# A change to a kernel

A Trainium2 kernel in raw Bass. Each change is traced through the code before it is run; then its result is given, and at the end why.

## The inputs

From the reference program:

~~~python
kernel_name = 'mk_perceiver_d1_seqx_r4_4e488f'
~~~

The reference program's inputs, by name, type and shape:

~~~text
x: float32 [64, 32, 256]
ctx_768: float32 [64, 257, 192]
mask_BxS_bf1: bool [64, 32]
mask_BxS2_bf1: bool [64, 257]
L0_xattn_Wq: float32 [256, 128]
L0_xattn_Wk: float32 [192, 128]
L0_xattn_Wv: float32 [192, 256]
L0_xattn_W_film_in: float32 [256, 512]
L0_xattn_b_film_in: float32 [512]
L0_xattn_W_film_out: float32 [256, 512]
L0_xattn_b_film_out: float32 [512]
L0_xattn_g_norm_in: float32 [256]
L0_xattn_b_norm_in: float32 [256]
L0_xattn_g_norm_out: float32 [256]
L0_xattn_b_norm_out: float32 [256]
L0_xattn_g_ffn: float32 [256]
L0_xattn_b_ffn: float32 [256]
L0_xattn_W1: float32 [256, 1024]
L0_xattn_b1: float32 [1024]
L0_xattn_W2: float32 [1024, 256]
L0_xattn_b2: float32 [256]
L0_xattn_log_dt: float32 [256]
L0_xattn_A_re: float32 [256, 64]
L0_xattn_A_im: float32 [256, 64]
L0_xattn_C_re: float32 [256, 64]
L0_xattn_C_im: float32 [256, 64]
L0_xattn_D_skip: float32 [256]
L0_xattn_mod_gate: float32 []
L0_attn_wq: float32 [256, 256]
L0_attn_wk: float32 [256, 256]
L0_attn_wv: float32 [256, 256]
L0_attn_wo: float32 [256, 256]
L0_ffn_w1: float32 [8, 256, 128]
L0_ffn_b1: float32 [8, 128]
L0_ffn_w2: float32 [8, 128, 256]
L0_ffn_b2: float32 [8, 256]
L0_ffn_centroids: float32 [8, 256]
L0_ffn_w_route: float32 [8, 256]
~~~

## The kernel

This version passes the check below. Parts that the changes do not touch are left out, as marked.

~~~python
from contextlib import ExitStack
import numpy as np
import concourse.bass as bass
from concourse import mybir
from concourse.alu_op_type import AluOpType as ALU
F32 = mybir.dt.float32
I32 = mybir.dt.int32
U8 = mybir.dt.uint8
BF16 = mybir.dt.bfloat16
ACT = mybir.ActivationFunctionType
AXX = mybir.AxisListType.X
ET = mybir.EngineType
NB, T, D = 64, 32, 256
G, DV = 257, 192
# ... lines 15 to 17 left out
BT = 128 // T
# ... lines 19 to 32 left out
class Tile:
    def __init__(self, n):
        self.n, self.p = n, n % 2
    def count(self, per, more):
        v = per * self.n + more
        return v if v > 0 else None
    def half(self, per, more):
        v = per * (self.n // 2) + more
        return v if v > 0 else None
def wait(eng, sem, value):
    if value is not None:
        eng.wait_ge(sem, value)
def build(nc, d, out):
    with ExitStack() as ctx:
# ... lines 47 to 52 left out
        mask_dram = nc.dram_tensor("mask_scratch", [NT, BT * G], BF16, kind="Internal").ap()
        any_dram = nc.dram_tensor("any_scratch", [NB, 1], F32, kind="Internal").ap()
        x_all = sb("x_all", [128, NT, D])
        head = sb("head", [128, 128 + T + 2 * 128 + DV])
        ident = head[:, 0:128]
# ... lines 58 to 72 left out
        gin, bin_, gout, bout, b2 = (rows5[:, k, :] for k in range(5))
        rep = sb("rep", [128, BT, 128])
        film1 = sb("film1", [128, 4 * D])
        film2 = sb("film2", [65, 4 * D])
# ... lines 77 to 91 left out
        ctx_n = [sb(f"ctx_n{i}", [128, BT, 2, DV]) for i in range(2)]
        ctx_l = [sb(f"ctx_l{i}", [128, DV]) for i in range(2)]
        ctx_t1 = [sb(f"ctx_t1_{i}", [128, BT, G]) for i in range(2)]
        ctx_t2 = [sb(f"ctx_t2_{i}", [128, BT // 2, G]) for i in range(2)]
        mask_t = [sb(f"mask_t{i}", [128, G], BF16) for i in range(2)]
# ... lines 97 to 117 left out
        work = sb("work", [128, BT, G])
        expo = sb("expo", [128, BT, G])
        prob = sb("prob", [128, BT, G])
        am = sb("am", [128, G])
# ... lines 122 to 127 left out
        wsel = sb("wsel", [128, BT, T])
        amT = sb("amT", [128, 2, 128])
        z = sb("z", [128, DV])
        zT1 = sb("zT1", [128, 128])
        zT2 = sb("zT2", [65, 128])
# ... lines 133 to 194 left out
        film_t = sb("film_t", [128, D])
        awqk = e_w1[:, 0, :].rearrange("p (a b) -> p a b", a=2)
        wvT = e_w1[:, 1, 0:2 * DV + 2].rearrange("p (a b) -> p a b", a=2)
# ... lines 198 to 201 left out
        vm8 = sb("vm8", [NB, G], U8)
        valid = prob[0:NB, 1, :]
        vm = sb("vm", [NB, G], BF16)
# ... lines 205 to 208 left out
        S = [SS[:, 0, :], SS[:, 1, :]]
        BB = ctx.enter_context(nc.psum_tensor("BB", [128, 2, 512], F32))
        PC = ctx.enter_context(nc.psum_tensor("PC", [128, 2, 512], F32))
        B0, B1, PA, C0 = BB[:, 0, :], BB[:, 1, :], PC[:, 0, :], PC[:, 1, :]
        D0, D1 = pb("D0"), pb("D1")
        names = ("ld_w ld_film ld_k ld_cent ld_head ld_vm ld_any ld_a ld_c scratch_out fills chain_v chain_g a_sq a_rec ca w8_v pw_g ld_rows scratch_any any_v "
                 "bnx_done rsx_done setup_dt setup_ang setup_exp setup_red setup_sin setup_prod kt_mm kt_sb kf_mm kf_sb "
                 "film_mm film_a film_g ld_w2 qkw_mm qkw_sb cent_ss cent_n cent_t route_a setup_v "
                 "wqc_mm wqc_v rep_mm srs_v xln_g qT_mm qT_a qk_mm qk_a sc_mm mr1_v nmax_v exp_a prob_v rsum_v wsel_g am_mm am_a amT_mm amT_a z_mm z_v zT_mm zT_a "
                 "fin_mm xf_v fwd_mm had_v inv_mm y_a y_mm xt_v st0_v rs0_g xtb_g hn_v hT_mm hT_a w1a_mm w1b_mm ga_a gb_a h2_mm xt2_v st1_v rs1_g "
# ... lines 219 to 224 left out
        ld_cn = [sem("ld_cn0"), sem("ld_cn1")]
        ld_xT = [sem("ld_xT0"), sem("ld_xT1")]
        st_out = [sem("st_out0"), sem("st_out1")]
        LD_CENT, LD_K, LD_FILM, LD_ROWS, LD_W, LD_W2, N_CTX, N_CN = 16 * 3, 16 * 2, 16 * 4, 16 * 2, 16 * 5, 16 * 3, 16 * 4, 16 * 2
        def tiles(first):
            return [Tile(first - k) if 0 <= first - k < NT else None for k in range(4)]
# ... lines 231 to 238 left out
        def _(sp):
# ... lines 240 to 248 left out
            def rest(a):
                at = ld_cn[a.p]
                sp.dma_start(ctx_n[a.p][:, :, :, :], d["ctx_n"][a.n]).then_inc(at, 16)
                sp.dma_start(ctx_l[a.p][:, :], d["ctx_l"][a.n]).then_inc(at, 16)
            def tokens(k):
                sp.dma_start(x_all[:, 4 * k:4 * k + 4, :], d["x"][:, 4 * k:4 * k + 4, :]).then_inc(ld_x[k], 16)
# ... lines 255 to 257 left out
            def step(a, dd):
                if a:
                    if a.n + 1 < NT:
                        queries(Tile(a.n + 1))
                    wait(sp, s["z_v"], a.count(1, -1))
# ... lines 263 to 272 left out
            tokens(0)
# ... lines 274 to 306 left out
            for k in range(1, 4):
                tokens(k)
# ... lines 309 to 318 left out
        def _(pool):
            ts, tt = nc.gpsimd.tensor_scalar, nc.gpsimd.tensor_tensor
            count = [0]
            def link(ins):
                ins.then_inc(s["chain_g"], 1)
                count[0] += 1
                pool.wait_ge(s["chain_g"], count[0])
            def refined(y, t, h, link):
                link(ts(t, y, y, h, ALU.mult, ALU.mult))
                return ts(y, t, 1.5, y, ALU.add, ALU.mult)
            def root_wide(w, y, h, t, n):
                link(ts(h, w, -0.5, None, ALU.mult))
                link(tt(y, w, mhalf[0:n, 0:w.shape[1]], ALU.pow))
                link(tt(t, y, y, ALU.mult))
                link(tt(t, t, h, ALU.mult))
                link(ts(t, t, 1.5, None, ALU.add))
                return tt(y, y, t, ALU.mult)
# ... lines 336 to 358 left out
            filled(zT2[64:65, :], 1.0)
# ... lines 360 to 362 left out
            def squared(x, y, to, last):
# ... lines 364 to 366 left out
                tt(o1, yy, pairs(xr), ALU.mult)
                link(tt(o2, yy, pairs(xi), ALU.mult))
                tt(zz[:, 0, :], o1[:, 0, :], o2[:, 1, :], ALU.subtract)
                ins = tt(zz[:, 1, :], o1[:, 1, :], o2[:, 0, :], ALU.add)
# ... lines 371 to 376 left out
            ts(vm[:, :], valid, MASKED, -MASKED, ALU.mult, ALU.add).then_inc(s["setup_v"], 1)
            are, aim = a3[:, 0, :], a3[:, 1, :]
            pool.wait_ge(s["ld_a"], 16)
            link(tt(a_abs[:, :, :], a3[:, 0:2, :], a3[:, 0:2, :], ALU.mult))
            tt(a_abs[:, 0, :], a_abs[:, 0, :], a_abs[:, 1, :], ALU.add).then_inc(s["a_sq"], 1)
            def roots(first, last):
                n = last - first
                v, y = var_x[:, :, first:last], rs_x[:, :, first:last]
                h, t, m = (b[:, 0:2 * n].rearrange("p (a b) -> p a b", a=2) for b in (nw_h, nw_t, mhalf))
                link(ts(v[:, 0, :], mean_x[:, first:last, 1], EPS, None, ALU.add))
                link(ts(v[:, 1, :], mean_x[:, first:last, 1], 1.0 + EPS, EPS * EPS, ALU.mult, ALU.add))
                ts(h, v, -0.5, None, ALU.mult)
                link(tt(y, v, m, ALU.pow))
                link(tt(t, y, y, ALU.mult))
                link(tt(t, t, h, ALU.mult))
                link(ts(t, t, 1.5, None, ALU.add))
                tt(y, y, t, ALU.mult).then_inc(s["rsx_done"], 1)
# ... lines 394 to 398 left out
            tt(o1, c2[:, :, :], pairs(are), ALU.mult)
            link(tt(o2, c2[:, :, :], pairs(aim), ALU.mult))
            link(tt(ca[:, 0, :], o1[:, 0, :], o2[:, 1, :], ALU.add))
            link(tt(ca[:, 1, :], o1[:, 1, :], o2[:, 0, :], ALU.subtract))
            tt(ca[:, :, :], ca[:, :, :], pairs(a_abs[:, 0, :]), ALU.mult).then_inc(s["ca"], 1)
            pool.wait_ge(s["w8_v"], 1)
            squared(8, 8, 9, False)
            squared(8, 9, 10, True)
            norm_inputs(Tile(0))
            pool.wait_ge(s["ld_cent"], LD_CENT)
            pool.wait_ge(s["ld_any"], 16)
# ... lines 410 to 425 stand in the diff
                link(root_wide(cent_s[:, :], cent_r[:, :], nw_h[0:NE, 0:1], nw_t[0:NE, 0:1], NE))
                link(ts(cent_r[:, :], cent_r[:, :], 1e12, None, ALU.min))
                ts(cent[:, :], cent[:, :], cent_r[:, :], None, ALU.mult).then_inc(s["cent_n"], 1)
            def links(name, tile, n):
                k = [0]
                def link(ins):
                    ins.then_inc(chains[name], 1)
                    k[0] += 1
                    wait(pool, chains[name], tile.count(n, k[0]))
                return link
            def norm(k, tile):
# ... lines 437 to 440 left out
                ts(h, v, EPS, -0.5, ALU.add, ALU.mult)
                link(ts(w, v, EPS, None, ALU.add))
                link(tt(rstd[k][:, 0:1], w, mhalf[:, 0:1], ALU.pow))
                refined(rstd[k][:, 0:1], t, h, link).then_inc(s[f"rs{k}_g"], 1)
            def length(tile):
# ... lines 446 to 451 left out
                link(tt(y, v, mhalf[:, 0:1], ALU.pow))
# ... lines 453 to 455 left out
            def result(t):
                wait(pool, s["acc_v"], t.count(NE + 1, NE + 1))
                wait(pool, st_out[t.p], t.half(16, 0))
                nc.gpsimd.tensor_tensor(out_sb[t.p][:, :], acc[0][:, :], acc[1][:, :], ALU.add).then_inc(s["fin_g"], 1)
            def step(a, b, c, dd):
                following = next_tile(a)
                def weights(t, q):
                    wait(pool, chains["tm"], t.count(1, 1))
                    wait(pool, s["rsum_v"], t.count(2, q + 1))
# ... lines 465 to 474 stand in the diff
                    nc.gpsimd.tensor_copy(tm_tile[:, :], text_m[:, a.n * BT:a.n * BT + BT]).then_inc(chains["tm"], 1)
                if dd and dd.n > 0:
                    result(Tile(dd.n - 1))
                if c:
                    wait(pool, s["x1_v"], c.count(1, 0))
                    nc.gpsimd.tensor_tensor(xb_c[:, :], x_all[:, c.n, :], bout[:, :], ALU.add).then_inc(s["xb_g"], 1)
                    norm(1, c)
                    norm(2, c)
                if following and a.n > 0:
                    norm_inputs(following)
# ... lines 485 to 487 left out
                if b:
                    norm(0, b)
                    wait(pool, s["hT_mm"], b.count(1, 1))
                    nc.gpsimd.tensor_tensor(xt_b[:, :], xt[:, :], b2[:, :], ALU.add).then_inc(s["xtb_g"], 1)
# ... lines 492 to 503 left out
        def _(act):
            A = nc.scalar.activation
            def copy(dst, src, done):
                A(dst, src, ACT.Copy).then_inc(s[done], 1)
            def gelus(dst, half, bank, bias, mm, done, tile):
                wait(act, s[mm], tile.count(1, 1))
                for k in range(4 * half, 4 * half + 4):
                    ins = A(dst[:, k, :], bank[:, 128 * (k % 4):128 * (k % 4) + 128], ACT.Gelu, bias=bias[:, k:k + 1])
                ins.then_inc(s[done], 1)
            def query(a):
                wait(act, s["qT_mm"], a.count(1, 1))
                copy(qT[:, :], PA[:, D:D + 128], "qT_a")
            def keyed(a, low=BB, first=D):
                wait(act, s["qk_mm"], a.count(1, 1))
                wait(act, s["sc_mm"], a.count(4, -4))
                for h, banks, shift in ((2, PC, 0), (0, low, first)):
                    if banks is BB:
                        wait(act, s["had_v"], a.count(2, -3))
                    for dst, at, n in ((qk1[a.p], 0, BT), (qk2[a.p], 128, BT // 2)):
# ... lines 523 to 528 stand in the diff
                    A(expo[:, 2 * q + k, :], S[k][:, 0:G], ACT.Exp, bias=nmax[:, 2 * q + k:2 * q + k + 1], scale=srs[:, a.n, 2 * q + k:2 * q + k + 1]).then_inc(s["exp_a"], 1)
            def step(a, b, c, dd):
                one = lambda t: t.count(1, 1)
                following = next_tile(a)
                if dd:
                    wait(act, s["xT3_mm"], one(dd))
# ... lines 535 to 545 stand in the diff
                if a and a.n > 1:
                    exps(a, 0)
# ... lines 548 to 557 stand in the diff
                    copy(kern_t[:, 1, :], D1[:, 0:D], "kt_sb")
                    exps(a, 0)
                    act.wait_ge(s["kf_mm"], 1)
                    copy(kern_f[:, :], D1[0:NF, D:2 * D], "kf_sb")
                if dd:
                    gelus(act2, 0, D1, e_b1, "e1a_mm", "g2a_a", dd)
                    wait(act, s["gT_mm"], one(dd))
                    copy(gateT[0:NE, :], PA[0:NE, 0:128], "gT_a")
                    gelus(act2, 1, D0, e_b1, "e1b_mm", "g2b_a", dd)
                if following:
                    keyed(following)
                if a:
                    exps(a, 1)
                if c:
                    wait(act, s["xT2_mm"], one(c))
                    copy(xT2[:, :], C0[:, 0:D], "xT2_a")
                if b:
                    wait(act, s["inv_mm"], one(b))
                    copy(yb[:, :], B0[:, D:2 * D], "y_a")
                if c:
                    wait(act, s["v_mm"], one(c))
                    A(xmT[:, :], C0[:, D:2 * D], ACT.Copy)
                    copy(v_c[:, :], C0[:, 0:D], "v_a")
                    wait(act, s["nmaxc_v"], one(c))
                    A(p_c[:, :], C0[:, D:D + T], ACT.Exp, bias=nmax_c[:, :], accum_out=sum_c[:, :]).then_inc(s["pc_a"], 1)
                if next_tile(following):
                    query(next_tile(following))
                if b:
                    A(ahead[:, :], b1[:, 0:1], ACT.Gelu)
                if c:
                    wait(act, s["r_mm"], one(c))
                    A(r_c[:, :, :, :].rearrange("p j b t -> p b j t"), C0[:, D:2 * D].rearrange("p (b j t) -> p b j t", b=BT, j=2), ACT.Copy).then_inc(s["r_a"], 1)
                if b:
                    wait(act, s["hT_mm"], one(b))
                    for k in range(2):
                        ins = A(hT[:, 128 * k:128 * k + 128], B0[:, 128 * k:128 * k + 128], ACT.Identity, bias=bffn[:, k:k + 1], scale=gffn[:, k:k + 1])
# ... lines 594 to 596 left out
                if b:
                    gelus(act1, 1, B0, b1, "w1b_mm", "gb_a", b)
            act.wait_ge(s["ld_a"], 16)
            A(a3[:, 2, :], a3[:, 2, :], ACT.Exp).then_inc(s["setup_dt"], 1)
            act.wait_ge(s["setup_ang"], 1)
            A(ang[:, 18, 0:128], s4a[:, 0, :], ACT.Exp).then_inc(s["setup_exp"], 1)
            act.wait_ge(s["setup_red"], 1)
            act.wait_ge(s["fills"], 2)
            A(ang[:, 19, 0:128], ang[:, 17, 0:128], ACT.Sin, bias=half_pi[:, :])
            A(ang[:, 19, 128:256], ang[:, 17, 128:256], ACT.Sin).then_inc(s["setup_sin"], 1)
            first = Tile(0)
            query(first)
            keyed(first, SS, 0)
            exps(first, 0)
            exps(first, 1)
            act.wait_ge(s["ld_k"], LD_K)
            for f, bank, edge in ((0, B0, D0), (1, B1, D1)):
                at = 2 * D * f
                act.wait_ge(s["film_mm"], f + 1)
# ... lines 616 to 623 stand in the diff
            run(step)
        @block.vector
        def _(dve):
            V = nc.vector
            n_chain = [0]
            def link(ins):
                ins.then_inc(s["chain_v"], 1)
                n_chain[0] += 1
                dve.wait_ge(s["chain_v"], n_chain[0])
            def tokens(first, last):
                for t in range(first, last):
                    if t % 4 == 0:
                        dve.wait_ge(ld_x[t // 4], 16)
                    link(V.bn_stats(bn_x[:, t % 2, :], x_all[:, t, :]))
                    ins = V.bn_aggr(mean_x[:, t, :], bn_x[:, t % 2, :])
                ins.then_inc(s["bnx_done"], 1)
            def root_rows(k, first, last):
                dve.wait_ge(s["rep_mm"], k + 1)
                n = last - first
                rs_rows = D1[:, 0:BT * n].rearrange("p (b n) -> p n b", b=BT)
                V.tensor_scalar(srs[:, first:last, :], rs_rows, SCALE, None, ALU.mult)
                V.tensor_scalar(nsrs[:, first:last, :], rs_rows, -SCALE, None, ALU.mult).then_inc(s["srs_v"], 1)
            def top_at(a, q, r8):
                return (((0, 2, 4, 8), (6, 10, 12, 14)) if a.n else ((0, 2, 4, 6), (8, 10, 12, 14)))[q][r8]
            def maxima(a, q):
                for k in range(2):
                    wait(dve, s["sc_mm"], a.count(4, 2 * q + k + 1))
                    V.max(top[:, 2 * q + k, 0:8], S[k][:, 0:G]).then_inc(chains["top"], 1)
                wait(dve, chains["top"], a.count(16, top_at(a, q, 0) + 2))
                V.tensor_tensor(nmax[:, 2 * q:2 * q + 2], top[:, 2 * q:2 * q + 2, 0], nsrs[:, a.n, 2 * q:2 * q + 2], ALU.mult).then_inc(s["nmax_v"], 1)
            def take(a, q):
                for k in range(2):
                    V.match_replace(work[:, 2 * q + k, :], top[:, 2 * q + k, 0:8], S[k][:, 0:G], TAKEN).then_inc(s["mr1_v"], 1)
# ... lines 657 to 659 left out
            def find8(a, q, r8, ks=(0, 1)):
                for k in ks:
                    if r8 == 1:
                        wait(dve, s["mr1_v"], a.count(4, 2 * q + k + 1))
# ... lines 664 to 670 left out
            def prob_of(a, q, k):
                wait(dve, s["am_mm"], a.count(1, 0))
                wait(dve, chains["taken"], a.count(12, 6 * q + 4 + k + 1))
                wait(dve, s["exp_a"], a.count(4, 2 * q + k + 1))
                V.scalar_tensor_tensor(prob[:, 2 * q + k, :], work[:, 2 * q + k, :], TAKEN, expo[:, 2 * q + k, :], ALU.is_equal, ALU.mult,
                                       accum_out=psum_row[:, 2 * q + k:2 * q + k + 1]).then_inc(s["prob_v"], 1)
            def sums(a, q):
                wait(dve, s["prob_v"], a.count(4, 2 * q + 2))
                wait(dve, s["wsel_g"], a.count(4, 2 * q - 2))
# ... lines 680 to 684 left out
            def context_sum(b):
                wait(dve, s["z_mm"], b.count(1, 1))
                V.scalar_tensor_tensor(z[:, :], ctx_l[b.p][:, :], am[:, G - 1:G], PA[:, 0:DV], ALU.mult, ALU.add).then_inc(s["z_v"], 1)
            def film_sum(b):
                wait(dve, s["fin_mm"], b.count(1, 1))
                wait(dve, chains["xhat"], b.count(1, 1))
                link(V.tensor_tensor(xf[:, :], xhat[b.n % 3][:, :], B0[:, 0:D], ALU.mult))
                V.tensor_tensor(xf[:, :], xf[:, :], B0[:, D:2 * D], ALU.add).then_inc(s["xf_v"], 1)
            def step(a, b, c, dd):
                one = lambda t: t.count(1, 1)
                following = next_tile(a)
                def gated(ks):
                    for k in ks:
                        bank = (D1, D0)[k // 2 % 2][:, k % 2 * D:k % 2 * D + D]
                        wait(dve, s["eo_mm"], dd.count(NE + 1, min(k // 2 * 2 + 2, NE + 1)))
                        if k == 0:
                            wait(dve, s["gate_v"], one(dd))
                            wait(dve, s["fin_g"], dd.count(1, 0))
                            V.scalar_tensor_tensor(acc[0][:, :], bank, gate[:, 0:1], x2[dd.p][:, :], ALU.mult, ALU.add).then_inc(s["acc_v"], 1)
                        elif k == 1:
                            V.tensor_scalar(acc[1][:, :], bank, gate[:, 1:2], None, ALU.mult).then_inc(s["acc_v"], 1)
                        else:
                            wait(dve, s["acc_v"], dd.count(NE + 1, k - 1))
                            if k < NE:
                                V.scalar_tensor_tensor(acc[k % 2][:, :], bank, gate[:, k:k + 1], acc[k % 2][:, :], ALU.mult, ALU.add).then_inc(s["acc_v"], 1)
                            else:
                                V.tensor_tensor(acc[0][:, :], bank, acc[0][:, :], ALU.add).then_inc(s["acc_v"], 1)
# ... lines 712 to 717 left out
                if c:
                    wait(dve, s["h2_mm"], one(c))
                    wait(dve, s["xtb_g"], one(c))
                    V.tensor_tensor(xt2[:, :], xt_b[:, :], B1[:, 0:D], ALU.add).then_inc(s["xt2_v"], 1)
# ... lines 722 to 734 left out
                if dd:
                    wait(dve, s["dots_a"], one(dd))
                    wait(dve, s["inorm_g"], one(dd))
                    V.scalar_tensor_tensor(logit[:, :], dots[:, NE:2 * NE], inorm[:, :], dots[:, 0:NE], ALU.mult, ALU.add).then_inc(chains["best"], 1)
# ... lines 739 to 748 left out
                if b and b.n > 0:
                    context_sum(b)
                if c:
# ... lines 752 to 754 left out
                    V.scalar_tensor_tensor(x1[:, :], u_c[:, :], rstd[1][:, 0:1], xb_c[:, :], ALU.mult, ALU.add).then_inc(s["x1_v"], 1)
# ... lines 756 to 772 left out
                if a and 2 <= a.n < 6:
                    tokens(2 * a.n + 4, 2 * a.n + 6)
# ... lines 775 to 781 left out
                if b:
                    wait(dve, s["fwd_mm"], one(b))
                    if following:
                        wait(dve, s["qk_mm"], one(following))
# ... lines 786 to 789 left out
                    if following:
                        wait(dve, s["qk_a"], following.count(2, 1))
# ... lines 792 to 805 left out
                if b:
                    wait(dve, chains["y"], b.count(2, 1))
                    V.tensor_tensor(yb[:, :], yb[:, :], B1[:, D:2 * D], ALU.add).then_inc(chains["y"], 1)
                if a:
                    find8(a, 0, 3, (0,))
                if b:
                    wait(dve, chains["y"], b.count(2, 2))
                    wait(dve, s["xln_g"], one(b))
                    V.tensor_tensor(xt[:, :], yb[:, :], xln[b.n % 3][:, :], ALU.add).then_inc(s["xt_v"], 1)
                if a:
                    find8(a, 0, 3, (1,))
                if b:
# ... lines 818 to 823 stand in the diff
                    wait(dve, s["s_mm"], one(c))
                    V.reduce_max(nmax_c[:, :], C0[:, D:D + T], AXX, negate=True).then_inc(s["nmaxc_v"], 1)
                if dd:
                    gated((3,))
                if c:
                    wait(dve, s["pc_a"], one(c))
                    link(V.reciprocal(rsum_c[:, :], sum_c[:, :]))
                    link(V.tensor_scalar(pn_c[:, :], p_c[:, :], rsum_c[:, :], None, ALU.mult))
                    V.transpose(pT_c[:, :], pn_c[:, :]).then_inc(chains["pT"], 1)
# ... lines 833 to 843 left out
                if c:
                    wait(dve, s["o2_mm"], one(c))
                    V.tensor_tensor(x2[c.p][:, :], x1[:, :], C0[:, 0:D], ALU.add).then_inc(s["x2_v"], 1)
# ... lines 847 to 853 left out
                if c:
                    wait(dve, chains["bn3"], one(c))
                    V.bn_aggr(mv[3][:, :], bn[3][:, :]).then_inc(s["st3_v"], 1)
                if a:
                    sums(a, 0)
                    take8(a, 1, 1)
                if dd:
                    gated(range(6, 8))
                if a:
# ... lines 863 to 870 stand in the diff
                yy = expw[:, y:y + n, :].rearrange("p m (u b) -> p (m u) b", u=2)
                o1, o2 = ang[:, temp:temp + n, :], ang[:, temp + n:temp + 2 * n, :]
                V.tensor_tensor(o1.rearrange("p m (u b) -> p (m u) b", u=2), yy, wide(expw[:, x, 0:128], 2 * n), ALU.mult)
                link(V.tensor_tensor(o2.rearrange("p m (u b) -> p (m u) b", u=2), yy, wide(expw[:, x, 128:256], 2 * n), ALU.mult))
                zz = expw[:, to:to + n, :]
                V.tensor_tensor(half(zz, 0), half(o1, 0), half(o2, 1), ALU.subtract)
                return V.tensor_tensor(half(zz, 1), half(o1, 1), half(o2, 0), ALU.add)
            first = Tile(0)
            dve.wait_ge(s["setup_dt"], 1)
# ... lines 880 to 883 left out
            V.tensor_scalar(turn[:, 0, :], b, 1 / TWO_PI, 0.25, ALU.mult, ALU.add)
            link(V.tensor_scalar(turn[:, 1, :], b, 1 / TWO_PI, None, ALU.mult))
            link(V.tensor_scalar(turn, turn, MAGIC, -MAGIC, ALU.add, ALU.add))
            link(V.scalar_tensor_tensor(red, turn, -PI_HI, wide(b, 2), ALU.mult, ALU.add))
            link(V.scalar_tensor_tensor(red, turn, -PI_LO, red, ALU.mult, ALU.add))
# ... lines 889 to 896 left out
            tokens(0, N_FIRST)
# ... lines 898 to 908 left out
            for q in range(2):
                maxima(first, q)
                take(first, q)
                for r8 in (1, 2, 3):
                    top8(first, q, r8)
                probs(first, q)
            dve.wait_ge(s["ca"], 1)
            d1, o1, o2, u0 = two(20), two(21), two(22), uu[:, 0, :].rearrange("p (a b) -> p a b", a=2)
            V.tensor_scalar(d1[:, 0, :], expw[:, 1, 0:128], -1.0, None, ALU.add)
# ... lines 918 to 926 left out
            for k in range(2):
                V.tensor_tensor(half(m1, k), half(expw[:, 8:11, :], 0), wide(u0[:, k, :], 3), ALU.mult)
                ins = V.tensor_tensor(half(m2, k), half(expw[:, 8:11, :], 1), wide(u0[:, k, :], 3), ALU.mult)
            link(ins)
            V.tensor_tensor(half(uu[:, 1:4, :], 0), half(m1, 0), half(m2, 1), ALU.add)
            link(V.tensor_tensor(half(uu[:, 1:4, :], 1), half(m1, 1), half(m2, 0), ALU.subtract))
            context_sum(first)
# ... lines 934 to 936 left out
            film_sum(first)
# ... lines 938 to 941 left out
        def _(pe):
            MM, TR = nc.tensor.matmul, nc.tensor.transpose
            def transposes(dst, src, done):
                for k in range(2):
                    ins = TR(dst[:, 128 * k:128 * k + 128], src[:, 128 * k:128 * k + 128], ident[:, :])
                ins.then_inc(s[done], 1)
            def query(a):
                wait(pe, ld_xT[a.p], a.half(16, 16))
                for k in range(2):
                    ins = MM(PA[:, D:D + 128], wq[:, k, :], xT[a.p][:, k, :], start=k == 0, stop=k == 1)
                ins.then_inc(s["qT_mm"], 1)
            def keyed(a, low=BB, first=D):
                wait(pe, s["qT_a"], a.count(1, 1))
                if low is SS:
                    wait(pe, s["mr1_v"], a.count(4, 0))
                    wait(pe, s["exp_a"], a.count(4, 0))
                banks = (low[:, 0, first:first + DV], low[:, 1, first:first + DV], PA[:, 0:DV], C0[:, 0:DV])
                for h, bank in enumerate(banks):
                    rows = slice(DH * h, DH * h + DH)
                    MM(bank[:, 0:128], wk[rows, 0:128], qT[rows, :], start=True, stop=True)
                for u in range(2):
                    for h, bank in enumerate(banks):
                        rows = slice(DH * h, DH * h + DH)
                        pairs = qT[rows, :].rearrange("p (b u t) -> p b u t", b=BT // 2, u=2)[:, :, u, :]
                        ins = MM(bank[64 * u:64 * u + 64, 128:192].rearrange("p (b t) -> p b t", b=BT // 2), wk[rows, 128:DV], pairs, start=True, stop=True)
                ins.then_inc(s["qk_mm"], 1)
            def scores(a, q):
                wait(pe, s["qk_a"], a.count(2, 2))
                if q == 0:
                    wait(pe, ld_ctx[a.p], a.half(N_CTX, N_CTX))
                else:
                    wait(pe, s["mr1_v"], a.count(4, 2))
                    wait(pe, s["exp_a"], a.count(4, 2))
                for u in range(2):
                    MM(S[u][:, 0:G], qk1[a.p][:, 2 * q + u, :, :].rearrange("p h t -> p (h t)"), ctx_t1[a.p][:, 2 * q + u, :], start=True, stop=False)
            def scores_end(a, q):
                for u in range(2):
                    rows = slice(64 * u, 64 * u + 64)
                    MM(S[u][:, 0:G], qk2[a.p][rows, q, :, :].rearrange("p h t -> p (h t)"), ctx_t2[a.p][rows, q, :], start=False, stop=False)
# ... lines 981 to 986 stand in the diff
                def wide(half, bank, w, xs, done, ms=range(4)):
                    for m in ms:
                        at = 128 * (4 * half + m)
                        for k in range(2):
                            ins = MM(bank[:, 128 * m:128 * m + 128], w[:, k, at:at + 128], xs[:, 128 * k:128 * k + 128], start=k == 0, stop=k == 1)
                    if done:
                        ins.then_inc(s[done], 1)
                def experts(ks):
                    for k in ks:
# ... lines 996 to 1002 left out
                        if k == NE:
                            wait(pe, s["gT_a"], one(dd))
                            MM(bank, gateT[:, :], e_b2[:, :], start=True, stop=True).then_inc(s["eo_mm"], 1)
                        else:
                            MM(bank, act2[:, k, :], e_w2[:, k, :], start=True, stop=True).then_inc(s["eo_mm"], 1)
                def down(half):
                    wait(pe, s[("ga_a", "gb_a")[half]], one(c))
                    for k in range(4 * half, 4 * half + 4):
                        ins = MM(B1[:, 0:D], act1[:, k, :], w2[:, k, :], start=k == 0, stop=k == HID // 128 - 1)
                    if half == 1:
# ... lines 1013 to 1018 left out
                if a and a.n == 2:
                    pe.wait_ge(s["cent_n"], 1)
                    pe.wait_ge(s["kf_sb"], 1)
                    for k in range(2):
                        ins = TR(D0[:, NE * k:NE * k + NE], cent[:, 128 * k:128 * k + 128], ident[0:NE, 0:NE])
                    ins.then_inc(s["cent_t"], 1)
                if dd:
                    if dd.n == 0:
                        pe.wait_ge(s["route_a"], 1)
                    wait(pe, s["xl3_v"], one(dd))
                    wait(pe, s["acc_v"], dd.count(NE + 1, 0))
# ... lines 1030 to 1036 stand in the diff
                    wait(pe, s["xT3_a"], one(dd))
# ... lines 1038 to 1085 stand in the diff
                if a and a.n > 1:
                    scores(a, 1)
                if b:
                    wait(pe, s["xf_v"], one(b))
                    wait(pe, s["xt2_v"], b.count(1, 0))
                    wait(pe, s["zT_a"], one(b))
                    wait(pe, s["r_a"], b.count(1, -1))
                    if dd:
                        wait(pe, s["gT_a"], one(dd))
                    for k, bank in enumerate((B0[:, 0:D], B1[:, 0:D], PA[:, D:2 * D], C0[:, D:2 * D])):
                        rows = slice(T * k, T * k + T)
                        ins = MM(bank[0:NF, :], dft_x[rows, :], xf[rows, :], start=True, stop=True)
                    ins.then_inc(s["fwd_mm"], 1)
                if following:
                    if c:
                        wait(pe, s["x2_v"], c.count(1, 0))
                    keyed(following)
                if a and a.n == 1:
                    state_kernel()
                    scores(a, 1)
                if a:
                    scores_end(a, 1)
                if dd:
                    experts(range(0, 2))
                if b:
                    wait(pe, s["had_v"], b.count(2, 2))
                    if following:
                        wait(pe, s["qk_a"], following.count(2, 2))
                    if b.n == 0:
                        pe.wait_ge(s["ld_w"], LD_W)
                    for k in range(BT):
                        ins = MM(B0[T * k:T * k + T, D:2 * D], dft_y[:, :], had[0:NF, k, :], start=True, stop=True)
# ... lines 1118 to 1122 left out
                if b:
                    MM(B1[:, :], zT1[:, :], film1[:, 512:1024], start=True, stop=False)
                    MM(B1[:, :], zT2[:, :], film2[:, 512:1024], start=False, stop=True).then_inc(s["y_mm"], 1)
                if c:
                    wait(pe, s["xT2_a"], one(c))
                    for m in range(2):
                        for k in range(2):
                            ins = MM(C0[:, D + 128 * m:D + 128 * m + 128], qk_w[:, k, 128 * m:128 * m + 128], xT2[:, 128 * k:128 * k + 128], start=k == 0, stop=k == 1)
                    for k in range(2):
                        ins = MM(C0[:, 0:D], xT2[:, 128 * k:128 * k + 128], wv_w[:, k, :], start=k == 0, stop=k == 1)
# ... lines 1133 to 1135 left out
                if c:
                    wait(pe, s["v_a"], one(c))
                    for k in range(BT):
                        rows = slice(T * k, T * k + T)
                        for m in range(2):
                            cols = slice(128 * m + T * k, 128 * m + T * k + T)
                            ins = MM(C0[rows, D:D + T], xmT[:, cols], xT2[:, cols], start=m == 0, stop=m == 1)
                    ins.then_inc(s["s_mm"], 1)
                if next_tile(following):
# ... lines 1145 to 1150 stand in the diff
                if c:
                    wait(pe, s["pt_v"], one(c))
                    for k in range(BT):
                        for j in range(4):
                            vals = v_c[:, :].rearrange("p (j2 j t) -> p j2 j t", j2=2, j=4)[:, :, j, :]
                            o = C0[T * j:T * j + T, D + 64 * k:D + 64 * k + 64].rearrange("p (a t) -> p a t", a=2)
                            ins = MM(o, pT_blk[:, k, :], vals, start=True, stop=True)
                    ins.then_inc(s["r_mm"], 1)
                if b:
                    wait(pe, s["hn_v"], one(b))
                    wait(pe, s["xt_v"], one(b))
                    transposes(B0, hn, "hT_mm")
                if dd:
                    experts(range(8, NE + 1))
                if c:
                    wait(pe, s["r_a"], one(c))
                    for k in range(2):
                        ins = MM(C0[:, 0:D], r_c[:, k, :, :].rearrange("p b t -> p (b t)"), wo_w[:, k, :], start=k == 0, stop=k == 1)
# ... lines 1169 to 1172 left out
                if b:
                    wide(1, B0, w1, hT, "w1b_mm")
            def film_rows(bank, f, rows):
                m = rows.stop - rows.start
                if m == 65:
                    MM(bank[0:65, :], one0[:, T + 2 * D:T + 2 * D + 65], brow[:, 512 * f:512 * f + 512], start=True, stop=False)
                for k in range(2):
                    ins = MM(bank[0:m, :], wvT[:, k, rows], wff[:, k, f * 512:f * 512 + 512], start=k == 0 and m == 128, stop=k == 1)
                if m == 65:
                    ins.then_inc(s["film_mm"], 1)
            def state_kernel():
                pe.wait_ge(s["film_a"], 2)
                for h, bank in enumerate((D0, D1)):
                    MM(bank[0:T, 0:D], one0[:, 0:T], one0[:, T + D * h:T + D * h + D], start=True, stop=False)
                for lag in range(T):
# ... lines 1188 to 1190 left out
                    for h, bank in enumerate((D0, D1)):
                        ns = slice(NS * h, NS * h + NS)
                        ins = MM(bank[rows, 0:D], hot[ns, T - 1 - lag:2 * T - 1 - lag], ang[ns, lag, :], start=0 < lag < 4, stop=lag >= T - 4)
                ins.then_inc(s["kt_mm"], 1)
                pe.wait_ge(s["kt_sb"], 1)
                for h in range(2):
                    for k in range(2):
                        ins = MM(D1[0:NF, D + 128 * h:D + 128 * h + 128], dft_k, kern_t[:, h, 128 * k:128 * k + 128], start=k == 0, stop=k == 1)
                ins.then_inc(s["kf_mm"], 1)
            def rows_of_roots(k, first, last):
                n = last - first
                pe.wait_ge(s["rsx_done"], k + 1)
                for b in range(BT):
                    ins = MM(D1[:, n * b:n * b + n], rep[:, b, :], rs_x[:, 0, first:last], start=True, stop=True)
                ins.then_inc(s["rep_mm"], 1)
            first = Tile(0)
            pe.wait_ge(s["ld_head"], 16)
            pe.wait_ge(s["fills"], 1)
            for k in range(2):
                ins = MM(D0[:, 0:128], pT_blk[:, :, :].rearrange("p a b -> p (a b)"), wq[:, k, :], start=k == 0, stop=k == 1)
            ins.then_inc(s["wqc_mm"], 1)
            pe.wait_ge(s["wqc_v"], 1)
            query(first)
            keyed(first, SS, 0)
            pe.wait_ge(s["fills"], N_FILLS)
            scores(first, 0)
            scores_end(first, 0)
            pe.wait_ge(s["ld_cent"], LD_CENT)
            rows_of_roots(0, 0, N_FIRST)
            pe.wait_ge(s["ld_film"], LD_FILM)
            pe.wait_ge(s["ld_k"], LD_K)
            film_rows(B0, 0, slice(0, 128))
            scores(first, 1)
            scores_end(first, 1)
            film_rows(D0, 0, slice(128, DV + 1))
# ... lines 1226 to 1236 stand in the diff
            scores(Tile(1), 0)
            scores_end(Tile(1), 0)
            query(Tile(2))
            run(step)
def _constants():
    f = np.float32
    n = 2 * T
    ph = 2 * np.pi * np.outer(np.arange(1, T), np.arange(T)) / n
    C, S = np.cos(ph), -np.sin(ph)
    one, alt, nil = np.ones((1, T)), ((-1.0) ** np.arange(T))[None], np.zeros((1, T))
# ... lines 1247 to 1255 left out
    return {
        "ident": np.eye(128, dtype=f),
# ... lines 1258 to 1266 left out
def kernel(**inputs):
# ... lines 1268 to 1274 left out
    ctxT = context.transpose(2, 0, 1).reshape(DV, NT, BT, G).transpose(1, 0, 2, 3)
# ... lines 1276 to 1283 left out
    arrays = {
        "a3": np.stack([halves(xa("A_re")), halves(xa("A_im")), log_dt], 1),
        "c2": np.stack([halves(xa("C_re")), halves(xa("C_im"))], 1),
        "head": np.concatenate([k["ident"], k["sel"], chunks(xa("Wq")).reshape(128, 256), xa("Wk").T], 1),
# ... lines 1288 to 1295 left out
        "ctx_n": context[:, :256].reshape(NT, BT, 2, 128, DV).transpose(0, 3, 1, 2, 4),
        "ctx_l": np.repeat(context[:, 256:].reshape(NT, BT, 1, DV), T, 2).reshape(NT, 128, DV),
        "ctxT1": ctxT[:, 0:128],
        "ctxT2": ctxT[:, 128:DV].reshape(NT, 64, BT // 2, 2, G).transpose(0, 3, 1, 2, 4).reshape(NT, 128, BT // 2, G),
# ... lines 1300 to 1317 left out
~~~

## The check

Each version is built for the chip and then run in the instruction-level simulator with its race detector on. The run must end, and the outputs must be finite and agree with the reference within bounds. A version can fail by a data race, a semaphore race, a deadlock, NaN or inf, wrong values, a read of memory that it has not written, or a refusal by the build. The simulator fills memory that was never written with NaN and refuses most reads of bytes that still belong to an earlier tile.

## Change 1, to the kernel above

~~~diff
--- before.py
+++ after.py
@@ -410,16 +410,12 @@
             link(nc.gpsimd.tensor_copy(text_m[:, :], tm8[:, :]))
             link(ts(text_m[:, :], text_m[:, :], 1.0 / H, None, ALU.mult))
             link(tt(text_m[:, :], text_m[:, :], anyb[:, :], ALU.mult))
-            def film_inputs():
+            def film_inputs(f, n):
                 pool.wait_ge(s["film_a"], 1)
                 pool.wait_ge(s["ld_rows"], LD_ROWS)
-                for f, n in ((film1, 128), (film2, 65)):
-                    link(tt(film_t[0:n, :], f[0:n, 0:D], bin_[0:n, :], ALU.mult))
-                    link(tt(f[0:n, D:2 * D], f[0:n, D:2 * D], film_t[0:n, :], ALU.add))
-                    ins = tt(f[0:n, 0:D], f[0:n, 0:D], gin[0:n, :], ALU.mult)
-                    if n == 128:
-                        link(ins)
-                ins.then_inc(s["film_g"], 1)
+                link(tt(film_t[0:n, :], f[0:n, 0:D], bin_[0:n, :], ALU.mult))
+                link(tt(f[0:n, D:2 * D], f[0:n, D:2 * D], film_t[0:n, :], ALU.add))
+                tt(f[0:n, 0:D], f[0:n, 0:D], gin[0:n, :], ALU.mult).then_inc(s["film_g"], 1)
             def centroids():
                 pool.wait_ge(s["cent_ss"], 1)
                 link(ts(cent_s[:, :], cent_s[:, :], TINY, None, ALU.max))
@@ -465,10 +461,12 @@
                     wait(pool, s["am_mm"], t.count(1, 0))
                     for k in (2 * q, 2 * q + 1):
                         nc.gpsimd.tensor_scalar(wsel[:, k, :], sel[:, :], rsum_row[:, k:k + 1], tm_tile[:, k:k + 1], ALU.mult, ALU.mult).then_inc(s["wsel_g"], 1)
+                if b and b.n == 0:
+                    film_inputs(film1, 128)
                 if b:
                     weights(b, 1)
                 if b and b.n == 0:
-                    film_inputs()
+                    film_inputs(film2, 65)
                     norm_inputs(a)
                 if a:
                     wait(pool, s["wsel_g"], a.count(4, 0))
@@ -523,6 +521,15 @@
                         ins = A(dst[:, :, h:h + 2, :].rearrange("p b h t -> p h b t"),
                                 banks[:, :, shift + at:shift + at + T * n].rearrange("p h (b t) -> p h b t", b=n), ACT.Copy)
                     ins.then_inc(s["qk_a"], 1)
+            def context_rows(b):
+                wait(act, s["am_mm"], b.count(1, 1))
+                copy(am[:, :], PA[:, 0:G], "am_a")
+                wait(act, s["amT_mm"], b.count(1, 1))
+                copy(amT[:, :, :].rearrange("p a b -> p (a b)"), PA[:, 0:256], "amT_a")
+            def context_columns(b):
+                wait(act, s["zT_mm"], b.count(1, 1))
+                A(zT1[:, :], PA[:, 256:384], ACT.Copy)
+                A(zT2[0:64, :], PA[0:64, 384:512], ACT.Copy).then_inc(s["zT_a"], 1)
             def exps(a, q):
                 for k in range(2):
                     wait(act, s["mr1_v"], a.count(4, 2 * q + k + 1))
@@ -535,11 +542,8 @@
                     copy(xT3[:, :], D0[:, 0:D], "xT3_a")
                     wait(act, s["lg_mm"], one(dd))
                     copy(dots[:, :], D0[:, D:D + 2 * NE], "dots_a")
-                if b:
-                    wait(act, s["am_mm"], one(b))
-                    copy(am[:, :], PA[:, 0:G], "am_a")
-                    wait(act, s["amT_mm"], one(b))
-                    copy(amT[:, :, :].rearrange("p a b -> p (a b)"), PA[:, 0:256], "amT_a")
+                if b and b.n > 0:
+                    context_rows(b)
                 if a and a.n == 2:
                     act.wait_ge(s["cent_t"], 1)
                     A(route[:, :, NE:2 * NE], D0[:, 0:2 * NE].rearrange("p (a b) -> p a b", a=2), ACT.Copy).then_inc(s["route_a"], 1)
@@ -548,10 +552,8 @@
                 if dd:
                     wait(act, s["nbest_v"], one(dd))
                     A(e_d[:, :], logit[:, :], ACT.Exp, bias=nbest[:, :]).then_inc(s["ed_a"], 1)
-                if b:
-                    wait(act, s["zT_mm"], one(b))
-                    A(zT1[:, :], PA[:, 256:384], ACT.Copy)
-                    A(zT2[0:64, :], PA[0:64, 384:512], ACT.Copy).then_inc(s["zT_a"], 1)
+                if b and b.n > 0:
+                    context_columns(b)
                 if b and b.n == 0:
                     act.wait_ge(s["kt_mm"], 1)
                     A(kern_t[:, 0, :], D0[:, 0:D], ACT.Copy)
@@ -616,8 +618,10 @@
                 A(film1[:, at:at + 2 * D], bank[:, :], ACT.Copy, scale=mgate)
                 A(film2[:, at:at + D], edge[0:65, 0:D], ACT.Identity, bias=row64[0:65, :], scale=mgate[0:65, :])
                 A(film2[:, at + D:at + 2 * D], edge[0:65, D:2 * D], ACT.Copy, scale=mgate[0:65, :]).then_inc(s["film_a"], 1)
+            context_rows(first)
             act.wait_ge(s["qkw_mm"], 1)
             A(qk_w[:, :, :].rearrange("p a b -> p (a b)"), C0[:, :], ACT.Copy, scale=0.25).then_inc(s["qkw_sb"], 1)
+            context_columns(first)
             query(Tile(1))
             keyed(Tile(1), SS, 0)
             query(Tile(2))
@@ -818,6 +822,8 @@
                     wait(dve, s["xt_v"], one(b))
                     link(V.bn_stats(bn[0][:, :], xt[:, :]))
                     V.bn_aggr(mv[0][:, :], bn[0][:, :]).then_inc(s["st0_v"], 1)
+                if a and a.n == 1:
+                    tokens(4, 8)
                 if dd:
                     gated((2,))
                 if c:
@@ -863,8 +869,6 @@
                     top8(a, 1, 2)
                 if dd:
                     gated(range(8, NE + 1))
-                if a and a.n == 1:
-                    tokens(4, 8)
             half = lambda v, k: v[:, :, 128 * k:128 * k + 128]
             wide = lambda v, n: v.rearrange("p (o b) -> p o b", o=1).broadcast_to([128, n, v.shape[1]])
             def powers(x, y, to, n, temp):
@@ -981,6 +985,35 @@
                 for u in range(2):
                     rows = slice(64 * u, 64 * u + 64)
                     MM(S[u][:, 0:G], pick_b[rows, q, :], mask_t[a.p][rows, :], start=False, stop=True).then_inc(s["sc_mm"], 1)
+            def mean(b):
+                wait(pe, s["prob_v"], b.count(4, 4))
+                wait(pe, s["wsel_g"], b.count(4, 4))
+                for k in range(BT):
+                    ins = MM(PA[T * k:T * k + T, 0:G], wsel[:, k, :], prob[:, k, :], start=True, stop=True)
+                ins.then_inc(s["am_mm"], 1)
+            def mean_columns(b):
+                wait(pe, s["am_a"], b.count(1, 1))
+                for k in range(2):
+                    ins = TR(PA[:, 128 * k:128 * k + 128], am[:, 128 * k:128 * k + 128], ident[:, :])
+                ins.then_inc(s["amT_mm"], 1)
+            def context_sum(b):
+                wait(pe, s["amT_a"], b.count(1, 1))
+                wait(pe, ld_cn[b.p], b.half(N_CN, N_CN))
+                for k in range(BT):
+                    for m in range(2):
+                        ins = MM(PA[T * k:T * k + T, 0:DV], amT[:, m, T * k:T * k + T], ctx_n[b.p][:, k, m, :], start=m == 0, stop=m == 1)
+                ins.then_inc(s["z_mm"], 1)
+            def context_columns(b):
+                wait(pe, s["z_v"], b.count(1, 1))
+                TR(PA[:, 256:384], z[:, 0:128], ident[:, :])
+                TR(PA[0:64, 384:512], z[:, 128:DV], ident[:, :]).then_inc(s["zT_mm"], 1)
+            def film_in(b):
+                wait(pe, s["zT_a"], b.count(1, 1))
+                wait(pe, s["gb_a"], b.count(1, 0))
+                if b.n == 0:
+                    pe.wait_ge(s["film_g"], 2)
+                MM(B0[:, :], zT1[:, :], film1[:, 0:512], start=True, stop=False)
+                MM(B0[:, :], zT2[:, :], film2[:, 0:512], start=False, stop=True).then_inc(s["fin_mm"], 1)
             def step(a, b, c, dd):
                 one = lambda t: t.count(1, 1)
                 following = next_tile(a)
@@ -1030,7 +1063,7 @@
                     transposes(D0, xl3, "xT3_mm")
                 if a and a.n in (3, 7):
                     rows_of_roots(a.n // 4 + 1, a.n + 1, (8, NT)[a.n // 4])
-                if a and a.n > 1:
+                if a and a.n > 2:
                     scores(a, 0)
                     scores_end(a, 0)
                 if dd:
@@ -1038,48 +1071,29 @@
                     for k in range(2):
                         ins = MM(D0[:, D:D + 2 * NE], xT3[:, 128 * k:128 * k + 128], route[:, k, :], start=k == 0, stop=k == 1)
                     ins.then_inc(s["lg_mm"], 1)
-                if b:
-                    wait(pe, s["prob_v"], b.count(4, 4))
-                    wait(pe, s["wsel_g"], b.count(4, 4))
+                if b and b.n > 0:
                     if following:
                         wait(pe, s["qT_a"], one(following))
-                    for k in range(BT):
-                        ins = MM(PA[T * k:T * k + T, 0:G], wsel[:, k, :], prob[:, k, :], start=True, stop=True)
-                    ins.then_inc(s["am_mm"], 1)
+                    mean(b)
                 if dd and dd.n in (0, 4):
                     wait(pe, s["srs_v"], dd.n // 4 + 2)
                 if dd:
                     wide(0, D1, e_w1, xT3, None, range(2))
-                if b:
-                    wait(pe, s["am_a"], one(b))
-                    for k in range(2):
-                        ins = TR(PA[:, 128 * k:128 * k + 128], am[:, 128 * k:128 * k + 128], ident[:, :])
-                    ins.then_inc(s["amT_mm"], 1)
+                if b and b.n > 0:
+                    mean_columns(b)
                 if dd:
                     wide(0, D1, e_w1, xT3, "e1a_mm", range(2, 4))
-                if b:
-                    wait(pe, s["amT_a"], one(b))
-                    wait(pe, ld_cn[b.p], b.half(N_CN, N_CN))
-                    for k in range(BT):
-                        for m in range(2):
-                            ins = MM(PA[T * k:T * k + T, 0:DV], amT[:, m, T * k:T * k + T], ctx_n[b.p][:, k, m, :], start=m == 0, stop=m == 1)
-                    ins.then_inc(s["z_mm"], 1)
+                if b and b.n > 0:
+                    context_sum(b)
                 if dd:
                     wait(pe, s["dots_a"], one(dd))
                     wide(1, D0, e_w1, xT3, None, range(2))
-                if b:
-                    wait(pe, s["z_v"], one(b))
-                    TR(PA[:, 256:384], z[:, 0:128], ident[:, :])
-                    TR(PA[0:64, 384:512], z[:, 128:DV], ident[:, :]).then_inc(s["zT_mm"], 1)
+                if b and b.n > 0:
+                    context_columns(b)
                 if dd:
                     wide(1, D0, e_w1, xT3, "e1b_mm", range(2, 4))
-                if b:
-                    wait(pe, s["zT_a"], one(b))
-                    wait(pe, s["gb_a"], b.count(1, 0))
-                    if b.n == 0:
-                        pe.wait_ge(s["film_g"], 1)
-                    MM(B0[:, :], zT1[:, :], film1[:, 0:512], start=True, stop=False)
-                    MM(B0[:, :], zT2[:, :], film2[:, 0:512], start=False, stop=True).then_inc(s["fin_mm"], 1)
+                if b and b.n > 0:
+                    film_in(b)
                 if dd:
                     wait(pe, s["gate_v"], one(dd))
                     TR(PA[0:NE, 0:128], gate[:, :], ident[:, :]).then_inc(s["gT_mm"], 1)
@@ -1145,6 +1159,11 @@
                     if dd:
                         wait(pe, s["gT_a"], one(dd))
                     query(next_tile(following))
+                if a and a.n == 1:
+                    wait(pe, s["mr1_v"], following.count(4, 0))
+                    wait(pe, s["exp_a"], following.count(4, 0))
+                    scores(following, 0)
+                    scores_end(following, 0)
                 if dd:
                     experts(range(4, 6))
                     experts(range(6, 8))
@@ -1226,11 +1245,16 @@
             film_rows(B1, 1, slice(0, 128))
             pe.wait_ge(s["srs_v"], 1)
             film_rows(D1, 1, slice(128, DV + 1))
+            mean(first)
             pe.wait_ge(s["ld_rows"], LD_ROWS)
             for m in range(2):
                 for k in range(2):
                     ins = MM(C0[:, m * D:m * D + D], awqk[:, k, 128 * m:128 * m + 128], awqk[:, k, D:2 * D], start=k == 0, stop=k == 1)
             ins.then_inc(s["qkw_mm"], 1)
+            mean_columns(first)
+            context_sum(first)
+            context_columns(first)
+            film_in(first)
             query(Tile(1))
             pe.wait_ge(s["qkw_sb"], 1)
             keyed(Tile(1), SS, 0)
~~~

### Trace

1. Hunks in order.
 - Pool `film_inputs(f, n)`: one film tile per call. Touches `film_t`, `film1`, `film2`; `film_g` now counts to 2.
 - Pool `step`: film1 goes before `weights(b, 1)`, film2 after it.
 - ACT: new `context_rows`, `context_columns` (PA, `am`, `amT`, `zT1`, `zT2`). The step uses are limited to `b.n > 0`, and tile 0 is done in setup around the `qkw_sb` copy.
 - DVE: `tokens(4, 8)` moves earlier within the step for a.n == 1 (`bn_x`, `mean_x`, `bnx_done`).
 - PE: new `mean`, `mean_columns`, `context_sum`, `context_columns`, `film_in` (PA, B0). Step uses are limited to `b.n > 0`; tile 0 goes in setup before `query(Tile(1))`.
 - PE: `scores(a, 0)` in the step from a.n > 2; tile 2's first scores are issued late in the step with a.n == 1 (S banks).

2. Pool film split. Could film1 before `weights(b, 1)` close a cycle? Film1 waits `film_a` >= 1, which ACT gives after its f = 0 copies. Those follow `film_mm` 1, from `film_rows(D0, 0, ...)`, issued on PE before `mean(first)`. Then `weights` raises `wsel_g` to 4 and `mean(first)` proceeds. Film2 follows and gives `film_g` = 2, for which `film_in` waits. The ACT f = 1 copies also precede `context_rows(first)` and need only earlier PE work. No cycle is visible here.

3. Pool data. The last film1 `tt` is no longer linked, but it writes `film1[:, 0:D]`; film2's first op writes `film_t`, whose previous reader was linked. ACT's f = 1 copies write columns 512 to 1023, apart from Pool's 0 to 511. `film_in` waits for both increments, so its film operands are complete; `zT2` row 64 is a fill, behind `pe.wait_ge(s["fills"], N_FILLS)`.

4. PE setup, bank PA. `mean(first)` writes PA columns 0:257. Column 256 belonged to tile 0's qT, and `keyed(first)` waited `qT_a` 1. Tile 0's qk in PA was read out by `qk_a` 2, waited in `scores(first, 0)`. Then `am_a` 1 precedes the transposes, `amT_a` 1 precedes the z products, `z_v` 1 precedes the zT transposes, and `zT_a` 1 (in `film_in`) precedes `query(Tile(1))`. Every reuse of PA in setup up to that point has a waiting line.

5. PE setup, other banks. C0 gets qkw products while ACT reads PA, a different bank. `film_in` writes B0, which ACT read for f = 0; `film_g` 2 implies `film_a` 1, so that read has ended. DVE `context_sum(first)` and `film_sum(first)` take `z_mm` 1 and `fin_mm` 1 as before. ACT's order, `context_rows`, qkw, `context_columns`, matches PE's order of mean, qkw, mean_columns, context_sum, context_columns: no crossed wait.

6. Waits removed from the PE step with a = 1, b = 0. The old block held, for b = 0: `prob_v` 4, `wsel_g` 4, `qT_a` one(following) = one(Tile(2)) = 3, `am_a`, `amT_a`, `ld_cn`, `z_v`, `zT_a`, `film_g`. All but one are carried into the setup calls. The one that is not is `wait(pe, s["qT_a"], one(following))`, now only under `b.n > 0`. Which access did it cover besides `mean`?

7. PE's stream after the change: `keyed(Tile(1), SS, 0)`, `scores(Tile(1), 0)` (waits `qk_a` 4), `scores_end`, `query(Tile(2))`, `run(step)`. `query(Tile(2))` writes `PA[:, D:D + 128]`, columns 256 to 383, and raises `qT_mm` to 3. ACT's matching `query(Tile(2))` waits `qT_mm` 3 and reads those same columns into `qT`, giving `qT_a` 3.

8. The step on PE with a = 1, b = 0, c = dd = None: a.n == 2 no; dd blocks no; a.n in (3, 7) no; a.n > 2 no; every `b.n > 0` block no; `scores(a, 1)` under a.n > 1 no. Next comes the forward transform. Its waits are `xf_v` 1, `xt2_v` count 0 (none), `zT_a` 1 (already met in setup), `r_a` count -1 (none). It then writes `PA[:, D:2 * D][0:NF, :]`, columns 256 to 511, overlapping tile 2's qT in partitions 0 to NF-1.

9. Can `xf_v` 1 imply ACT's read of tile 2's qT? `film_sum(first)` waits `fin_mm` 1 and the xhat chain, then adds from B0. `fin_mm` 1 is issued before `query(Tile(1))`, hence well before `query(Tile(2))`. DVE lines 934 to 936 are left out, but `qT_a` 3 feeds `keyed(following)`, whose `qT_a` wait on PE stands after the forward matmuls. `zT_a` 1 precedes `query(Tile(1))` on ACT. No printed line orders ACT's read before this write. Lines 1013 to 1018 are left out; what is seen of their surroundings belongs to `down` and c.

10. What the machine does. PE matmuls complete in order, so the forward write comes directly after the query write, while ACT is woken by `qT_mm` 3 and reads. The Trainium skill's PSUM page says two engines on one bank and quadrant at once raise `PSUM_COLLISION`, and asks for semaphores by bank. Here even the bytes coincide: a write against an unordered read. In the old version the `qT_a` 3 wait before `mean` closed this. For b.n > 0 the wait remains, so only this first step is exposed.

11. Remaining places. The late `scores(following, 0)` for tile 2 waits `mr1_v` 8 and `exp_a` 8, after tile 1's `scores_end(a, 1)`; ACT's `exps(a, 1)` for tile 1 needs nothing from it. `tokens(4, 8)` still comes before the a.n == 2 call, so `bnx_done` keeps its order, and it waits `ld_x[1]`. Operands remain legal: Pool touches SBUF only, and transposes and matmuls write PSUM.

12. Weighing. No cycle, missing initial write or new operand fault was found. The unguarded reuse of PA columns 256 to 383 by the first forward transform against ACT's copy of tile 2's qT stands on every schedule, since no semaphore joins them. It may also spoil values, but the race detector should meet it first. A data race is forecast.

Verdict before the run: it fails with a data race (chance of passing: 7 in 100).

### Result

The version failed with a data race.

~~~text
PsumBankConflict: PSUM bank conflict (core 0): Activation READ(PC) and the earlier PE WRITE(PC) both use PSUM bank 4, partitions 0-31, and nothing orders them: the earlier instruction is PE instruction #89 and engine Activation is only synchronized with PE instructions through #86.
Prior Instruction I-5911 :  PE Matmult out=[dt.float32@PC_set+256:[[1024, 96], [1, 256]]] in=[dt.float32@xf_set+16384:[[256, 32], [1, 256]], dt.float32@cols_set+26048:[[405, 32], [1, 96]]] start_tensor_calc=True stop_tensor_calc=True tile_size=(32, 128) tile_position=(64, 0) 
Current Instruction I-1589 : ACT Activation wait:S[qT_mm]>=3 out=[dt.float32@qT_set:[[128, 128], [1, 128]]] in=[dt.float32@PC_set+256:[[1024, 128], [1, 128]], 0, 1, 0] func=ActivationFunctionType.Copy  update:S[qT_a]++1
  F
~~~

## Trying a fix

Steps 6 to 10 found this fault. PE #89 is the forward transform into PA at column 256 with 96 partitions; I-1589 is the setup `query(Tile(2))` copy, which waits `qT_mm` 3. PE must wait for its `qT_a` 3.

~~~diff
--- before.py
+++ after.py
@@ -1102,4 +1102,6 @@
                 if b:
                     wait(pe, s["xf_v"], one(b))
+                    if following:
+                        wait(pe, s["qT_a"], one(following))
                     wait(pe, s["xt2_v"], b.count(1, 0))
                     wait(pe, s["zT_a"], one(b))
~~~

In the first step `following` is tile 2, so PE now waits for `qT_a` 3 before the forward matmuls. ACT gives it in setup from `qT_mm` 3, already issued, so no cycle arises. Later steps met the same count before `mean(b)`. The remaining risk is a second fault in the early tile 2 scores or the moved `tokens(4, 8)`, whose surroundings are partly left out. Chance of passing: 86 in 100.

The patched version passed the check.

The pass confirms, in the simulator only and not on a chip, that PE's wait for `qT_a` 3 before the forward matmuls closes the race. The patch cures the fault: later steps had already met their count before `mean(b)`. In the first step it also holds back the forward matmuls into B0 and B1; a wait inside the loop, before the matmul into `PA[:, D:2 * D]`, would spare them.

## Why change 1 failed

The deciding rule, that two engines must not use one PSUM bank and quadrant unordered, is in the Trainium skill's PSUM page. Before change 1, the wait on `qT_a` stood before tile 0's mean, in the same step and ahead of the forward write. A chip has the same exposure: that page reports collisions with wrong read data, and here the bytes overlap too. Not run on a chip.

The trace in hindsight. The forecast was right. Steps 6 to 9 decided it: the one dropped wait, the copy at `qT_mm` 3, and the forward write over columns 256 to 383.

Step 2 is incomplete: "The ACT f = 1 copies also precede `context_rows(first)` and need only earlier PE work" omits that ACT waits `film_mm` 2, from `film_rows(D1, 1, ...)`, which PE issues after `pe.wait_ge(s["srs_v"], 1)`, a DVE increment. Step 5's "matches PE's order" is loose: ACT copies the qkw products after both copies of `context_rows(first)`, while PE issues those products before `mean_columns(first)`. No wait is crossed, since PE waits for `qkw_sb` only before `keyed(Tile(1), SS, 0)`. Step 10's "directly after" is too strong: the wait on `xf_v` and the forward matmuls into B0 and B1 stand between the two PA writes, but none of them waits for ACT's copy.

Step 9 noted lines 934 to 936 and 1013 to 1018 as left out; the message settles that they hold no ordering of this pair. The patched version's pass meets, in the simulator only, the doubts over the split film inputs, tile 2's early scores and the moved `tokens(4, 8)`; no run tested these hunks alone.

To carry over. When work is moved out of a loop's first trip and its block is put under a condition, list each wait in that block and check which later accesses outside it, in the same trip or after, relied on it. Here that was the forward transform's write into PA.
